# A change to a kernel

A Trainium2 kernel in Tile. Each change is traced through the code before it is run; then its result is given, and at the end why.

## The inputs

From the reference program:

~~~python
kernel_name = 'mk_flamingo_gated_d2_seqx_r2_d0c4ad'
~~~

The reference program's inputs, by name, type and shape:

~~~text
x: float32 [4, 1024, 1024]
ctx_2048: float32 [4, 1024, 1024]
g_xattn: float32 [2]
g_ffn: float32 [2]
L0_ffn_weight: float32 [1024, 1024]
L0_ffn_norm_weight: float32 [1024]
L1_ffn_router_w: float32 [1024, 8]
L1_ffn_Wa: float32 [8, 1024, 128]
L1_ffn_Wb: float32 [8, 128, 1024]
~~~

## The kernel

This version passes the check below. Parts that the changes do not touch are left out, as marked.

~~~python
import math
from contextlib import ExitStack
import concourse.bass as bass
import concourse.tile as tile
from concourse import bass_isa, mybir
from concourse.ap import dram_disjoint_views
from concourse.masks import make_identity, make_upper_triangular
from concourse._compat import with_exitstack
F32 = mybir.dt.float32
BF16 = mybir.dt.bfloat16
I32 = mybir.dt.int32
U32 = mybir.dt.uint32
# ... lines 13 to 16 left out
PSUM = bass.MemoryType.PSUM
DRAM = bass.MemoryType.DRAM
P = 128
D = 1024
NB = D // P
HALF = 512
NE = 8
TOP_K = 2
NC = 2 * NE
ORDERED = {
    mybir.EngineType.PE, mybir.EngineType.DVE, mybir.EngineType.Activation, mybir.EngineType.Pool,
}
W_COL, K_COL, B_COL, XW = D, D + 2, D + 3, D + 4
# ... lines 30 to 38 left out
MAGIC = 1.5 * 2.0**23
# ... lines 40 to 42 left out
def flamingo_kernel(
# ... lines 44 to 48 left out
    g_xattn: bass.AP,
    g_ffn: bass.AP,
    w_t: bass.AP,
    gamma: bass.AP,
    w_router: bass.AP,
    wa: bass.AP,
    wb: bass.AP,
    out: bass.AP,
):
    nc = tc.nc
    B, S, _ = x.shape
    NT = B * S // P
    TPB = S // P
# ... lines 62 to 64 left out
    const = ctx.enter_context(tc.tile_pool(name="const", bufs=1))
    small = ctx.enter_context(tc.tile_pool(name="small", bufs=4))
    dram = ctx.enter_context(tc.tile_pool(name="dram", bufs=1, space=DRAM))
    ident = const.tile([P, P], F32, name="ident")
    make_identity(nc, ident)
# ... lines 70 to 76 left out
    nc.gpsimd.memset(neg_magic, -MAGIC)
# ... lines 78 to 84 left out
    nc.sync.dma_start(gamma_sb, gamma.partition_broadcast(P))
    mean_all = const.tile([P, NT], F32, name="mean_all")
    a_all = const.tile([P, NT], F32, name="a_all")
    amax_all = const.tile([P, NT], F32, name="amax_all")
    w0T = const.tile([P, NB, D], BF16, name="w0T")
    w_scale = const.tile([P, 1], F32, name="w_scale")
    NTOK = NT * P
    LIST = NTOK // P
# ... lines 93 to 98 stand in the diff
    x1_dram = [dram.tile([P, D], F32, name=f"x1_{t}", tag=f"x1_{t}") for t in range(NT)]
    def power(dst, src, exponent):
        nc.gpsimd.tensor_tensor(dst, src, exponent, ALU.pow)
    def mean_var(src, name):
        st = small.tile([P, 2, 6], F32, tag="st", name=f"st_{name}")
        for j in range(2):
            nc.vector.bn_stats(st[:, j, :], src[:, j * HALF : (j + 1) * HALF])
        mv = small.tile([P, 2], F32, tag="mv", name=f"mv_{name}")
        nc.vector.bn_aggr(mv, st.rearrange("p a b -> p (a b)"))
        return mv
    def rsqrt_var(mv, name):
        ve = small.tile([P, 1], F32, tag="ve", name=f"ve_{name}")
        nc.vector.tensor_scalar(ve, mv[:, 1:2], LN_EPS, None, ALU.add)
# ... lines 112 to 114 left out
    def normalize(dst, src, mv, rstd, name, scale=1.0):
        if scale != 1.0:
            k = small.tile([P, 1], F32, tag="lnk", name=f"lnk_{name}")
            nc.vector.tensor_scalar(k, rstd, scale, None, ALU.mult)
        else:
            k = rstd
        nb = small.tile([P, 1], F32, tag="lnb", name=f"lnb_{name}")
        nc.vector.tensor_scalar(nb, mv[:, 0:1], k, -1.0, ALU.mult, ALU.mult)
        nc.scalar.activation(dst, src, AF.Identity, bias=nb, scale=k)
    def cols(k):
        return slice(k * P, (k + 1) * P)
    with ExitStack() as s1:
        w1 = s1.enter_context(tc.tile_pool(name="w1", bufs=2))
        wqp = s1.enter_context(tc.tile_pool(name="wqp", bufs=4))
        ps_t = s1.enter_context(tc.tile_pool(name="ps_t", bufs=2, space=PSUM))
        ps_m = s1.enter_context(tc.tile_pool(name="ps_m", bufs=3, space=PSUM))
# ... lines 131 to 133 left out
        NH = HALF // P
# ... lines 135 to 137 left out
        def total(src, name, mean=None, func=AF.Copy):
            tot = small.tile([P, 1], F32, tag=f"tot{func == AF.Copy}", name=f"tot_{name}")
            if mean is None:
                nc.scalar.activation(junk(), src, func, accum_out=tot)
# ... lines 142 to 144 left out
        class Fp8:
            def scales(self, amax, eps):
# ... lines 147 to 149 left out
                self.up = small.tile([P, NB], F32, tag=f"up{name[0]}", name=f"up_{name}")
# ... lines 151 to 154 left out
                self.down = small.tile([P, NB], F32, tag=f"down{name[0]}", name=f"down_{name}")
# ... lines 156 to 178 left out
        class Media(Fp8):
            def __init__(self, t):
                self.t, self.name = t, f"w{t}"
# ... lines 182 to 184 left out
            def range(self):
                rmax = small.tile([P, NB], F32, tag="rmaxw", name=f"rmax_{self.name}")
                nc.vector.tensor_reduce(
                    rmax, self.c.rearrange("p (b k) -> p b k", k=P), AX.X, ALU.max,
                    apply_absolute_value=True,
                )
                self.amax = small.tile([P, NB], F32, tag="bmax", name=f"bmax_{self.name}")
                nc.gpsimd.partition_all_reduce(self.amax, rmax, P, RED.max)
# ... lines 193 to 195 left out
            def quantize(self):
                self.scales(self.amax, W_EPS)
                self.round(self.c, self.size)
                b, hf, j = self.t // TPB, self.t % TPB // NH, self.t % NH
                if j == 0:
                    wqs[b, hf] = wqp.tile([P, NB, HALF], F32, tag="wq", name=f"wq_{b}_{hf}")
# ... lines 202 to 209 left out
        class Rows(Fp8):
            def __init__(self, t):
                self.t, self.name = t, f"x{t}"
# ... lines 213 to 227 left out
            def normalize(self):
                t = self.t
                nb = small.tile([P, 1], F32, tag="nba", name=f"nb_a{t}")
                nc.vector.tensor_scalar(nb, self.mu, self.rstd, -1.0, ALU.mult, ALU.mult)
                self.h = w1.tile([P, D], F32, tag="h", name=f"h_{t}")
                nc.scalar.activation(self.h, self.x, AF.Identity, bias=nb, scale=self.rstd)
                self.size = w1.tile([P, D], BF16, tag="sizex", name=f"size_{self.name}")
                nc.scalar.activation(self.size, self.x, AF.Abs, bias=nb, scale=self.rstd)
            def range(self):
                self.amax = small.tile([P, NB], F32, tag="amaxx", name=f"amax_{self.name}")
                nc.vector.tensor_reduce(
                    self.amax, self.h.rearrange("p (b k) -> p b k", k=P), AX.X, ALU.max,
                    apply_absolute_value=True,
                )
# ... lines 242 to 247 left out
            def transpose(self):
                self.pt = []
                for g in range(2):
                    pt = ps_t.tile([P, 4, P], F32, tag="pt", name=f"ptx_{self.t}_{g}")
                    for j in range(4):
                        nc.tensor.transpose(pt[:, j, :], self.hd[:, 4 * g + j, :], ident)
                    self.pt.append(pt)
            def take(self):
                self.hT = w1.tile([P, NB, P], F32, tag="hT", name=f"hT_{self.t}")
                for g in range(2):
                    nc.scalar.copy(self.hT[:, 4 * g : 4 * g + 4, :], self.pt[g])
# ... lines 259 to 325 left out
        rows = [Rows(t) for t in range(NT)]
# ... lines 327 to 329 left out
        def step(t):
            near, new, ahead, past = (at(rows, t + i) for i in (1, 2, 3, -1))
# ... lines 332 to 372 left out
            last = t - (NT - TPB)
# ... lines 374 to 389 left out
        with tc.manual_schedule(engines=ORDERED):
# ... lines 391 to 406 left out
            for t in range(1, TPB):
# ... lines 408 to 414 left out
                if t == 2:
                    stats(rows[1])
                elif t == 3:
                    rows[2].load()
                    rows[3].load()
                elif t == 5:
                    rows[1].range()
                    rows[1].quantize()
                    stats(rows[2])
            for t in range(NT):
                step(t)
            rows[NT - 1].residual()
            rows[NT - 1].spread()
            rows[NT - 1].factor()
            rows[NT - 1].extreme()
# ... lines 430 to 437 left out
    aq_all = const.tile([P, NT], F32, name="aq_all")
# ... lines 439 to 442 left out
    before = const.tile([P, P], BF16, name="before")
    make_upper_triangular(nc, before, 1.0, diag=False)
    ones16 = const.tile([P, P], BF16, name="ones16")
    nc.gpsimd.memset(ones16, 1.0)
    unit_i = const.tile([P, NU], I32, name="unit_i")
    nc.gpsimd.iota(unit_i, pattern=[[1, NU]], base=0, channel_multiplier=0)
    unit_f = const.tile([P, NU], F32, name="unit_f")
    nc.vector.tensor_copy(unit_f, unit_i)
    class_f = unit_f[:, 0:NC]
    token = const.tile([P, NT], I32, name="token")
    nc.gpsimd.iota(token, pattern=[[P, NT]], base=0, channel_multiplier=1)
    seen = const.tile([P, NC], BF16, name="seen")
    nc.gpsimd.memset(seen, 0.0)
# ... lines 456 to 468 stand in the diff
    )
    nc.sync.dma_start(list_dram[NROW : NROW + 1, :], nowhere[0:1, 0:P])
    zero = w2.tile([P, XW], F32, tag="u", name="zero", bufs=1)
# ... lines 472 to 478 stand in the diff
        nc.sync.dma_start(xs[t][:, 0:D], x1_dram[t])
    def load_keys(t):
        kvs[t] = w2.tile([P, D], F32, tag="kv", name=f"kv_{t}")
        nc.sync.dma_start(kvs[t], mr[t])
    def load_values(t):
        vTs[t] = w2.tile([P, NB, P], F32, tag="vT", name=f"vT_{t}")
        nc.sync.dma_start(vTs[t].rearrange("p k j -> p (k j)"), vr[t])
    def load_router():
        nc.sync.dma_start(wr_sb, w_router.rearrange("(k p) e -> p k e", p=P))
    def load_expert(e):
        nc.sync.dma_start(wa_sb[:, e, :, :], wa[e].rearrange("(k p) r -> p k r", p=P))
    def halves(hf):
        return slice(hf * HALF, (hf + 1) * HALF)
    class BitLinear:
        def __init__(self, t):
            self.t, self.x = t, xs[t][:, 0:D]
        def scale(self):
            t = self.t
            self.u = w2.tile([P, D], F32, tag="u", name=f"u2_{t}", bufs=1)
            nc.vector.scalar_tensor_tensor(
                self.u, self.x, mean_all[:, t : t + 1], gamma_sb, ALU.subtract, ALU.mult
# ... lines 500 to 505 left out
        def quantize(self):
            nc.vector.tensor_scalar(self.u, self.u, QN, MAGIC, ALU.max, ALU.add)
            self.q = w2.tile([P, D], BF16, tag="q16", name=f"q16_{self.t}", bufs=1)
            nc.scalar.activation(self.q, self.u, AF.Identity, bias=neg_magic)
        def transpose(self):
            self.pt = ps_t.tile([P, NB, P], BF16, tag="pt", name=f"ptq_{self.t}")
            for k in range(NB):
                nc.tensor.transpose(self.pt[:, k, :], self.q[:, k * P : (k + 1) * P], ident16)
            self.qT = w2.tile([P, NB, P], BF16, tag="qT16", name=f"qT16_{self.t}", bufs=1)
            nc.scalar.copy(self.qT, self.pt)
        def product(self, hf):
            cols = halves(hf)
            po = ps_a.tile([P, HALF], F32, tag="acc", name=f"f0_{self.t}_{hf}")
            for k in range(NB):
                nc.tensor.matmul(
                    po, self.qT[:, k, :], w0T[:, k, cols],
                    start=(k == 0), stop=(k == NB - 1),
                )
            self.po = po
        def add(self, hf):
            cols = halves(hf)
            nc.vector.scalar_tensor_tensor(
                self.x[:, cols], self.po, f0_scale, self.x[:, cols], ALU.mult, ALU.add
            )
        def moments(self):
            self.mv = mean_var(self.x, f"c{self.t}")
            self.rstd = rsqrt_var(self.mv, f"c{self.t}")
# ... lines 533 to 538 left out
        def queries(self):
            t = self.t
            qs[t] = w2.tile([P, D], F32, tag="q", name=f"q_{t}")
            nc.scalar.activation(qs[t], self.x, AF.Identity, bias=self.nb, scale=self.k)
    class Softmax:
        def __init__(self, t, mb):
            self.t, self.mb, self.name = t, mb, f"{t}_{mb}"
        def scores(self):
            t, mb, kv = self.t, self.mb, kvs[self.t]
            sc = ps_s.tile([P, D], F32, tag="sc", name=f"sc_{self.name}")
            for nh in range(2):
                nc.tensor.matmul(
                    sc[:, halves(nh)], qs[t][:, mb * P : (mb + 1) * P], kv[:, halves(nh)],
# ... lines 552 to 554 left out
            nc.vector.tensor_reduce(nmax, sc, AX.X, ALU.max, negate=True)
            self.rden = small.tile([P, 1], F32, tag="rden", name=f"rden_{self.name}")
            self.e = w2.tile([P, D], F32, tag="e", name=f"e_{self.name}", bufs=3)
            self.den = small.tile([P, 1], F32, tag="den", name=f"den_{self.name}")
            nc.scalar.activation(self.e, sc, AF.Exp, bias=nmax, accum_out=self.den)
        def total(self):
            nc.vector.reciprocal(self.rden, self.den)
        def weights(self):
            nc.scalar.activation(self.e, self.e, AF.Copy, scale=self.rden)
# ... lines 564 to 576 stand in the diff
                            eT[32 * q : 32 * q + 32, i, :, :],
                            sq[32 * i : 32 * i + 32, q, :, :, :].rearrange(
                                "a k j b -> a k (j b)"
                            ),
                        )
                eTs[t, hf] = eT
    sqs, eTs, avs = {}, {}, {}
    def attend(t, hf, piece):
        if piece == 0:
            avs[t] = ps_v.tile([P, HALF], F32, tag="av", name=f"av_{t}_{hf}")
        eT, po = eTs[t, hf], avs[t]
        for k in (2 * piece, 2 * piece + 1):
            nc.tensor.matmul(
                po.rearrange("p (j i b) -> p j i b", j=4, i=4),
                vTs[t][:, k, :],
                eT[:, :, k, :].rearrange("p i (j b) -> p j i b", j=4),
                start=(k == 0), stop=(k == NB - 1),
            )
    def attended(t, hf):
        cols, x = halves(hf), xs[t]
        nc.vector.scalar_tensor_tensor(
            x[:, cols], avs[t], tg_x1, x[:, cols], ALU.mult, ALU.add
        )
    class Route:
        def __init__(self, t):
            self.t, self.x = t, xs[t]
        def moments(self):
            t = self.t
            self.mv = mean_var(self.x, f"d{t}")
            ve = small.tile([P, 1], F32, tag="ve", name=f"ve_d{t}")
            nc.vector.tensor_scalar(ve, self.mv[:, 1:2], LN_EPS, None, ALU.add)
            self.rstd = self.x[:, K_COL : K_COL + 1]
            power(self.rstd, ve, neg_half)
            self.nrm = small.tile([P, 1], F32, tag="nrm", name=f"nrm_{t}")
            nc.gpsimd.tensor_scalar(
                self.nrm, self.mv[:, 1:2], self.rstd, self.rstd, ALU.mult, ALU.mult
            )
            power(self.nrm, self.nrm, half_c)
            nc.gpsimd.tensor_scalar(
                self.nrm, self.nrm, math.sqrt(D), NORM_EPS, ALU.mult, ALU.max
            )
        def normalize(self):
            t = self.t
            nb = self.x[:, B_COL : B_COL + 1]
            nc.vector.tensor_scalar(nb, self.mv[:, 0:1], self.rstd, -1.0, ALU.mult, ALU.mult)
            self.h = w2.tile([P, D], F32, tag="h", name=f"hm_{t}", bufs=1)
            nc.scalar.activation(
                self.h, self.x[:, 0:D], AF.Identity, bias=nb, scale=self.rstd
            )
        def transpose(self, g):
            if g == 0:
                self.hT = w2.tile([P, NB, P], F32, tag="mT", name=f"hmT_{self.t}", bufs=1)
            self.pt = ps_t.tile([P, 4, P], F32, tag="pt", name=f"pt_hmT_{self.t}_{g}")
            for j in range(4):
                k = 4 * g + j
                nc.tensor.transpose(
                    self.pt[:, j, :], self.h[:, k * P : (k + 1) * P], ident
                )
        def take(self, g):
            nc.scalar.copy(self.hT[:, 4 * g : 4 * g + 4, :], self.pt)
        def logits(self):
            self.pr = ps_a.tile([P, NE], F32, tag="acc", name=f"pr_{self.t}")
            for k in range(NB):
                nc.tensor.matmul(
                    self.pr, self.hT[:, k, :], wr_sb[:, k, :],
                    start=(k == 0), stop=(k == NB - 1),
                )
        def softmax(self):
            t = self.t
            nc.vector.reciprocal(self.nrm, self.nrm)
            lg = small.tile([P, NE], F32, tag="lg", name=f"lg_{t}")
            nc.vector.tensor_scalar(lg, self.pr, self.nrm, None, ALU.mult)
            lmax = small.tile([P, 1], F32, tag="lmax", name=f"lmax_{t}")
            nc.vector.tensor_reduce(lmax, lg, AX.X, ALU.max, negate=True)
            self.pe = small.tile([P, NE], F32, tag="pe", name=f"pe_{t}")
            self.den = small.tile([P, 1], F32, tag="rsum", name=f"rsum_{t}")
            nc.scalar.activation(self.pe, lg, AF.Exp, bias=lmax, accum_out=self.den)
        def choose(self):
# ... lines 655 to 659 left out
            idx = small.tile([P, 8], U32, tag="idx", name=f"idx_{t}")
            nc.vector.max_index(idx, top, pe)
            idf = small.tile([P, TOP_K], F32, tag="idf", name=f"idf_{t}")
            nc.vector.tensor_copy(idf, idx[:, 0:TOP_K])
            wsum = small.tile([P, 1], F32, tag="wsum", name=f"wsum_{t}")
            nc.vector.tensor_tensor(wsum, top[:, 0:1], top[:, 1:2], ALU.add)
# ... lines 666 to 668 left out
            nc.vector.tensor_scalar(rw[:, 2:3], top[:, 0:1], wsum, tg_f1, ALU.mult, ALU.mult)
            i0, i1 = idf[:, 0:1], idf[:, 1:2]
            rise = small.tile([P, 2], F32, tag="rise", name=f"rise_{t}")
            nc.gpsimd.tensor_scalar(rise[:, 0:1], i0, i1, None, ALU.is_lt)
            nc.gpsimd.tensor_scalar(rise[:, 1:2], i0, i1, None, ALU.is_gt)
            kept = small.tile([P, 2], F32, tag="kept", name=f"kept_{t}")
            nc.gpsimd.tensor_scalar(kept, rw[:, 0:2], rise[:, 0:1], None, ALU.mult)
# ... lines 676 to 682 stand in the diff
            nc.gpsimd.tensor_scalar(self.cls[:, 1:2], i0, i1, float(NE), ALU.max, ALU.add)
        def classify(self):
            self.oh = small.tile([P, NC], BF16, tag="oh", name=f"oh_{self.t}")
            for i in range(TOP_K):
                part = slice(i * NE, (i + 1) * NE)
                nc.vector.tensor_scalar(
                    self.oh[:, part], class_f[:, part], self.cls[:, i : i + 1], None,
                    ALU.is_equal,
                )
        def count(self):
            self.pk = ps_t.tile([P, NC], F32, tag="pt", name=f"pk_{self.t}")
            nc.tensor.matmul(self.pk, ones16, seen, start=True, stop=False)
            nc.tensor.matmul(self.pk, before, self.oh, start=False, stop=True)
        def enlist(self):
            t = self.t
            ahead = small.tile([P, NC], F32, tag="ahead", name=f"ahead_{t}")
            nc.vector.tensor_tensor(ahead, self.pk, self.oh, ALU.mult)
            nc.vector.tensor_tensor(seen, seen, self.oh, ALU.add)
            rank = small.tile([P, TOP_K], F32, tag="rank", name=f"rank_{t}")
            nc.vector.tensor_reduce(
                rank, ahead.rearrange("p (i e) -> p i e", i=TOP_K), AX.X, ALU.add
            )
            self.slot = small.tile([P, TOP_K], I32, tag="slot", name=f"slot_{t}")
            nc.vector.scalar_tensor_tensor(
                self.slot, self.cls, float(NTOK), rank, ALU.mult, ALU.add
            )
        def send(self):
# ... lines 710 to 716 stand in the diff
                )
    def step(t, mb, before):
        now = Softmax(t, mb) if 0 <= t < NT else None
        lin, lin2 = lins.get(t + 1), lins.get(t + 2)
        done = t - 1 if 0 < t <= NT else None
        route, listed = routes.get(t - 2), routes.get(t - 3)
        if route and mb == 3:
            route.transpose(0)
            route.take(0)
        if now:
            now.scores()
        if before:
            before.turn()
        if now:
            now.total()
            now.weights()
        if mb == 0:
            if listed:
                listed.count()
            if route:
                attended(t - 2, 1)
                route.moments()
        elif mb == 1:
            if lin:
                lin.product(1)
            if route:
                route.normalize()
            if listed:
                listed.enlist()
            if lin2:
                lin2.scale()
        elif mb == 2:
            if listed:
                listed.send()
            if lin:
                lin.add(1)
            if lin2:
                lin2.clip()
        elif mb == 3:
            if route:
                route.transpose(1)
                route.take(1)
            if lin:
                lin.moments()
        elif mb == 4:
            if done is not None:
                attended(done, 0)
            if lin2:
                lin2.quantize()
        elif mb == 5:
# ... lines 767 to 769 left out
            if route:
                route.softmax()
        elif mb == 6:
            if route:
                route.choose()
        elif mb == 7:
            if route:
                route.classify()
            if lin2:
                lin2.add(0)
        if done is not None:
            attend(done, mb // 4, mb % 4)
            if mb == 7:
                routes[done] = Route(done)
        if mb == 4 and route:
            route.logits()
        elif mb == 5 and lin2:
            lin2.transpose()
        elif mb == 6 and lin2:
            lin2.product(0)
        if mb == 0 and 0 <= t < NT:
            load_values(t)
        if mb == 2 and t + 3 < NT:
            load_rows(t + 3)
            lins[t + 3] = BitLinear(t + 3)
        if mb == 3 and 0 <= t + 1 < NT:
            load_keys(t + 1)
        if mb == 4 and t == 0:
            load_router()
# ... lines 799 to 942 stand in the diff
                )
# ... lines 944 to 987 stand in the diff
]
_OUTS = [((4, 1024, 1024), "float32")]
def kernel(**inputs):
    import numpy as _np
    import concourse.bacc as _bacc
    import concourse.tile as _tile
    from concourse import mybir as _mybir
# ... lines 995 to 1001 left out
    for name in _INS:
        a = _np.ascontiguousarray(inputs[name])
        arrays[f"in_{name}_dram"] = a
        args.append(
            nc.dram_tensor(
                f"in_{name}_dram", a.shape, _mybir.dt.from_np(a.dtype), kind="ExternalInput"
            ).ap()
        )
    for i, (shape, dtype) in enumerate(_OUTS):
        dt = _mybir.dt.from_np(_np.dtype(dtype))
        args.append(nc.dram_tensor(f"out_{i}_dram", shape, dt, kind="ExternalOutput").ap())
# ... lines 1013 to 1016 left out
~~~

## The check

Each version is built for the chip and then run in the instruction-level simulator with its race detector on. The run must end, and the outputs must be finite and agree with the reference within bounds. A version can fail by a data race, a semaphore race, a deadlock, NaN or inf, wrong values, a read of memory that it has not written, or a refusal by the build. The simulator fills memory that was never written with NaN and refuses most reads of bytes that still belong to an earlier tile. Tile gives a tile its slot at its first write; tiles of one tag take their slots in the order in which the code first writes them, while other ready work may be reordered; a deadlock over slots is found when the kernel is built.

## Change 1, to the kernel above

~~~diff
--- before.py
+++ after.py
@@ -93,6 +93,9 @@
     NROW = NC * LIST
     NS = (NTOK + (NE - 1) * (P - 1)) // P
     NU = 2 * NS
+    LATE = 3
+    EARLY = 12
+    assert EARLY <= ((NT - LATE) * P - (NE - 1) * (P - 1)) // P
     x3_dram = dram.tile([NTOK + 1, XW], F32, name="x3")
     x4_dram = dram.tile([NTOK + 1, D], F32, name="x4")
     list_dram = dram.tile([NROW + 1, P], I32, name="lists")
@@ -456,13 +459,15 @@
     wts = ctx.enter_context(tc.tile_pool(name="wts", bufs=1))
     wa_sb = wts.tile([P, NE, NB, P], F32, name="wa_sb")
     wr_sb = wts.tile([P, NB, NE], F32, name="wr_sb")
-    s2 = ExitStack()
-    w2 = s2.enter_context(tc.tile_pool(name="w2", bufs=2))
-    ps_s = s2.enter_context(tc.tile_pool(name="ps_s", bufs=2, space=PSUM))
-    ps_t = s2.enter_context(tc.tile_pool(name="ps_t2", bufs=1, space=PSUM))
-    ps_v = s2.enter_context(tc.tile_pool(name="ps_v", bufs=2, space=PSUM))
-    ps_a = s2.enter_context(tc.tile_pool(name="ps_a", bufs=1, space=PSUM))
-    nowhere = w2.tile([P, NROW], I32, tag="sq", name="nowhere")
+    eT_wb = wts.tile([P, 2, NE // 2 * D], F32, name="eT_wb")
+    eT_all = eT_wb.rearrange("p h (i k j) -> p h i k j", i=4, k=NB)
+    wb_sb = eT_wb.rearrange("p h (e d) -> p (h e) d", d=D)
+    w2 = ctx.enter_context(tc.tile_pool(name="w2", bufs=2))
+    ps_s = ctx.enter_context(tc.tile_pool(name="ps_s", bufs=2, space=PSUM))
+    ps_t = ctx.enter_context(tc.tile_pool(name="ps_t2", bufs=1, space=PSUM))
+    ps_v = ctx.enter_context(tc.tile_pool(name="ps_v", bufs=2, space=PSUM))
+    ps_a = ctx.enter_context(tc.tile_pool(name="ps_a", bufs=1, space=PSUM))
+    nowhere = w2.tile([P, NROW], I32, tag="kv", name="nowhere")
     nc.gpsimd.memset(nowhere, NTOK)
     nc.sync.dma_start(
         list_dram[0:NROW, :].rearrange("(p a) b -> p (a b)", p=P), nowhere
@@ -472,7 +477,10 @@
     nc.gpsimd.memset(zero, 0.0)
     nc.sync.dma_start(x3_dram[NTOK : NTOK + 1, :], zero[0:1, :])
     nc.sync.dma_start(x4_dram[NTOK : NTOK + 1, :], zero[0:1, 0:D])
-    lists = dram_disjoint_views(list_dram, TOP_K)
+    lists = dram_disjoint_views(list_dram, 2 * TOP_K)
+    x3_parts = dram_disjoint_views(x3_dram, 2)
+    def late(t):
+        return int(t >= NT - LATE)
     xs, kvs, qs, vTs = {}, {}, {}, {}
     def load_rows(t):
         xs[t] = w2.tile([P, XW], F32, tag="x", name=f"y_{t}", bufs=6)
@@ -564,13 +572,16 @@
         def turn(self):
             t, hf, j = self.t, self.mb // 4, self.mb % 4
             if j == 0:
-                sqs[t] = w2.tile([P, 4, NB, 4, 32], F32, tag="sq", name=f"sq_{t}_{hf}")
+                sq = w2.tile([P, 4, XW], F32, tag="sq", name=f"sq_{t}_{hf}")
+                sqs[t] = sq.rearrange("p i m -> p (i m)")[:, 0 : 4 * D].rearrange(
+                    "p (q k j b) -> p q k j b", q=4, k=NB, j=4
+                )
             sq = sqs[t]
             nc.vector.transpose(
                 sq[:, :, :, j, :], self.e.rearrange("p (k q a) -> p q k a", k=NB, q=4)
             )
             if j == 3:
-                eT = w2.tile([P, 4, NB, P], F32, tag="eT", name=f"eT_{t}_{hf}")
+                eT = eT_all[:, hf]
                 for i in range(4):
                     for q in range(4):
                         nc.sync.dma_start(
@@ -676,7 +687,7 @@
             moved = small.tile([P, 2], F32, tag="moved", name=f"moved_{t}")
             nc.gpsimd.tensor_scalar(moved, rw[:, 1:3], rise[:, 1:2], None, ALU.mult)
             nc.gpsimd.tensor_tensor(self.x[:, W_COL : W_COL + 2], kept, moved, ALU.add)
-            nc.sync.dma_start(x3_dram[t * P : (t + 1) * P, :], self.x)
+            nc.sync.dma_start(x3_parts[late(t)][t * P : (t + 1) * P, :], self.x)
             self.cls = small.tile([P, TOP_K], F32, tag="cls", name=f"cls_{t}")
             low = self.cls[:, 0:1]
             nc.gpsimd.tensor_scalar(low, i0, i1, None, ALU.min)
@@ -710,7 +721,7 @@
             t = self.t
             for i in range(TOP_K):
                 nc.gpsimd.indirect_dma_start(
-                    lists[i].rearrange("r c -> (r c)").unsqueeze(1),
+                    lists[2 * late(t) + i].rearrange("r c -> (r c)").unsqueeze(1),
                     bass.IndirectOffsetOnAxis(ap=self.slot[:, i : i + 1], axis=0),
                     token[:, t : t + 1],
                     None,
@@ -799,144 +810,186 @@
         elif mb == 4 and 0 < t <= NE:
             load_expert(t - 1)
         return now
-    lins, now, routes = {}, None, {}
-    load_rows(0)
-    lins[0] = BitLinear(0)
-    with tc.manual_schedule(engines=ORDERED):
-        for t in range(-2, NT + 3):
-            for mb in range(NB):
-                now = step(t, mb, now)
-    s2.close()
-    plan = ctx.enter_context(tc.tile_pool(name="plan", bufs=1))
-    wb_sb = plan.tile([P, NE, D], F32, name="wb_sb")
-    for e in range(NE):
-        nc.sync.dma_start(wb_sb[:, e, :], wb[e])
-    idx = plan.tile([P, NU], I32, name="idx")
-    experts = plan.tile([1, NU], I32, name="experts")
-    with ExitStack() as s3:
-        p3 = s3.enter_context(tc.tile_pool(name="p3", bufs=1))
-        ps_p = s3.enter_context(tc.tile_pool(name="ps_p", bufs=1, space=PSUM))
-        def column(name, n=1, dtype=F32, rows=NC):
-            return p3.tile([rows, n], dtype, name=name)
-        upto = column("upto", NC, BF16)
-        make_upper_triangular(nc, upto, 1.0, diag=True)
-        nc.gpsimd.memset(upto[0:NE, NE:NC], 0.0)
-        row_i = column("row_i", dtype=I32, rows=NU)
-        nc.gpsimd.iota(row_i, pattern=[[1, 1]], base=0, channel_multiplier=1)
-        row_f = column("row_f", rows=NU)
-        nc.vector.tensor_copy(row_f, row_i)
-        kind_i, expert_i = column("kind_i", dtype=I32), column("expert_i", dtype=I32)
-        nc.vector.tensor_scalar(kind_i, row_i[0:NC, :], 3, None, ALU.arith_shift_right)
-        nc.vector.tensor_scalar(expert_i, row_i[0:NC, :], NE - 1, None, ALU.bitwise_and)
-        kind = column("kind")
-        nc.vector.tensor_copy(kind, kind_i)
-        vals = column("vals", 3)
-        nc.vector.tensor_copy(vals[:, 1:2], expert_i)
-        nc.vector.memset(vals[:, 2:3], 1.0)
-        count = ps_p.tile([NC, 1], F32, name="count")
-        nc.tensor.matmul(count, seen, ones16[:, 0:1], start=True, stop=True)
-        units = column("units")
-        nc.vector.tensor_scalar(
-            units, count, 1.0 / P, (P - 1) / (2.0 * P), ALU.mult, ALU.add
-        )
-        nc.vector.tensor_scalar(units, units, MAGIC, MAGIC, ALU.add, ALU.subtract)
-        units16 = column("units16", dtype=BF16)
-        nc.vector.tensor_copy(units16, units)
-        ends_ps = ps_p.tile([NC, 1], F32, name="ends_ps")
-        nc.tensor.matmul(ends_ps, upto, units16, start=True, stop=True)
-        ends = column("ends")
-        nc.vector.scalar_tensor_tensor(ends, kind, float(NS), ends_ps, ALU.mult, ALU.add)
-        starts = column("starts")
-        nc.vector.tensor_tensor(starts, ends, units, ALU.subtract)
-        nc.vector.tensor_scalar(
-            vals[:, 0:1], row_f[0:NC, :], float(LIST), starts, ALU.mult, ALU.subtract
-        )
-        of = column("of", NU)
-        nc.vector.tensor_scalar(of, unit_f[0:NC, :], starts, None, ALU.is_ge)
-        nc.vector.scalar_tensor_tensor(
-            of, unit_f[0:NC, :], ends, of, ALU.is_lt, ALU.mult
-        )
-        er = ps_p.tile([1, NU], F32, name="er")
-        nc.tensor.matmul(er, vals[:, 1:2], of, start=True, stop=True)
-        nc.vector.tensor_copy(experts, er)
-        got = ps_p.tile([NU, 3], F32, name="got")
-        nc.tensor.matmul(got, of, vals, start=True, stop=True)
-        rest = column("rest", rows=NU)
-        nc.vector.tensor_scalar(rest, row_f, float(NROW), None, ALU.subtract)
-        base = column("base", rows=NU)
-        nc.vector.tensor_copy(base, got[:, 0:1])
-        rows_f = column("rows_f", rows=NU)
-        nc.vector.scalar_tensor_tensor(rows_f, got[:, 2:3], rest, base, ALU.mult, ALU.add)
-        rows = column("rows", dtype=I32, rows=NU)
-        nc.vector.tensor_scalar(rows, rows_f, float(NROW), None, ALU.add)
-        lists_i = column("lists_i", P, I32, rows=NU)
-        nc.gpsimd.indirect_dma_start(
-            lists_i, None, list_dram[:, :], bass.IndirectOffsetOnAxis(ap=rows[:, :1], axis=0)
-        )
-        lists_f = column("lists_f", P, rows=NU)
-        nc.vector.tensor_copy(lists_f, lists_i)
-        pl = ps_p.tile([P, NU], F32, name="pl")
-        nc.tensor.transpose(pl, lists_f, ident[0:NU, 0:NU])
-        nc.vector.tensor_copy(idx, pl)
-    w3 = ctx.enter_context(tc.tile_pool(name="w3", bufs=2))
-    ps_d = ctx.enter_context(tc.tile_pool(name="ps_d", bufs=2, space=PSUM))
-    ps_t3 = ctx.enter_context(tc.tile_pool(name="ps_t3", bufs=2, space=PSUM))
-    ps_u = ctx.enter_context(tc.tile_pool(name="ps_u", bufs=2, space=PSUM))
+    plans = ctx.enter_context(tc.tile_pool(name="plans", bufs=1))
+    upto = plans.tile([NC, NC], BF16, name="upto")
+    make_upper_triangular(nc, upto, 1.0, diag=True)
+    nc.gpsimd.memset(upto[0:NE, NE:NC], 0.0)
+    row_i = plans.tile([P, 1], I32, name="row_i")
+    nc.gpsimd.iota(row_i, pattern=[[1, 1]], base=0, channel_multiplier=1)
+    row_f = plans.tile([P, 1], F32, name="row_f")
+    nc.vector.tensor_copy(row_f, row_i)
+    kind = plans.tile([NC, 1], F32, name="kind")
+    nc.vector.tensor_scalar(kind, row_f[0:NC, :], float(NE), None, ALU.is_ge)
+    expert = plans.tile([NC, P], F32, name="expert")
+    nc.gpsimd.memset(expert, 0.0)
+    nc.vector.scalar_tensor_tensor(
+        expert[:, 0:1], kind, -float(NE), row_f[0:NC, :], ALU.mult, ALU.add
+    )
+    nc.vector.tensor_scalar(expert, expert, expert[:, 0:1], None, ALU.add)
+    nc.vector.scalar_tensor_tensor(
+        expert[:, 0:1], kind, -float(NE), row_f[0:NC, :], ALU.mult, ALU.add
+    )
+    class Plan:
+        def __init__(self, name, n, classes, earlier=None):
+            self.name, self.n, self.nc, self.earlier = name, n, classes, earlier
+            self.idx = self.tile("idx", P, n, I32)
+            self.experts = self.tile("experts", 1, n, I32)
+        def tile(self, name, rows, cols=1, dtype=F32):
+            return plans.tile([rows, cols], dtype, name=f"{name}_{self.name}")
+        def measure(self):
+            n, e = self.nc, self.earlier
+            count = ps_a.tile([n, 1], F32, tag="acc", name=f"count_{self.name}")
+            nc.tensor.matmul(count, seen[:, 0:n], ones16[:, 0:1], start=True, stop=True)
+            half = (P - 1) / (2.0 * P)
+            u = self.tile("units", n)
+            nc.vector.tensor_scalar(u, count, 1.0 / P, half if e else -half, ALU.mult, ALU.add)
+            nc.vector.tensor_scalar(u, u, MAGIC, MAGIC, ALU.add, ALU.subtract)
+            if e:
+                nc.vector.tensor_tensor(u[0 : e.nc, :], u[0 : e.nc, :], e.taken, ALU.subtract)
+            self.units = u
+            self.units16 = self.tile("units16", n, dtype=BF16)
+            nc.vector.tensor_copy(self.units16, u)
+        def place(self):
+            n, e = self.nc, self.earlier
+            ends_ps = ps_a.tile([n, 1], F32, tag="acc", name=f"ends_ps_{self.name}")
+            nc.tensor.matmul(ends_ps, upto[0:n, 0:n], self.units16, start=True, stop=True)
+            ends, starts = self.tile("ends", n), self.tile("starts", n)
+            nc.vector.scalar_tensor_tensor(
+                ends, kind[0:n, :], float(NS - EARLY), ends_ps, ALU.mult, ALU.add
+            )
+            nc.vector.tensor_tensor(starts, ends, self.units, ALU.subtract)
+            self.vals = self.tile("vals", n, 2)
+            nc.vector.memset(self.vals[:, 1:2], 1.0)
+            nc.vector.tensor_scalar(
+                self.vals[:, 0:1], row_f[0:n, :], float(LIST), starts, ALU.mult, ALU.subtract
+            )
+            if e:
+                nc.vector.tensor_tensor(
+                    self.vals[0 : e.nc, 0:1], self.vals[0 : e.nc, 0:1], e.taken, ALU.add
+                )
+            self.of = self.tile("of", n, self.n)
+            nc.vector.tensor_scalar(self.of, unit_f[0:n, 0 : self.n], starts, None, ALU.is_ge)
+            nc.vector.scalar_tensor_tensor(
+                self.of, unit_f[0:n, 0 : self.n], ends, self.of, ALU.is_lt, ALU.mult
+            )
+            if not e:
+                first = self.tile("first", n)
+                nc.vector.tensor_scalar(first, starts, float(self.n), None, ALU.min)
+                self.taken = self.tile("taken", n)
+                nc.vector.tensor_scalar(
+                    self.taken, ends, float(self.n), first, ALU.min, ALU.subtract
+                )
+        def find(self):
+            n, m = self.nc, self.n
+            er = ps_a.tile([P, m], F32, tag="acc", name=f"er_{self.name}")
+            nc.tensor.matmul(er, expert[0:n, :], self.of, start=True, stop=True)
+            nc.vector.tensor_copy(self.experts, er[0:1, :])
+            if not self.earlier:
+                self.wrow = self.tile("wrow", P, m, I32)
+                nc.vector.tensor_scalar(self.wrow, er, float(P), row_f, ALU.mult, ALU.add)
+            got = ps_a.tile([m, 2], F32, tag="acc", name=f"got_{self.name}")
+            nc.tensor.matmul(got, self.of, self.vals, start=True, stop=True)
+            rest, base = self.tile("rest", m), self.tile("base", m)
+            nc.vector.tensor_scalar(rest, row_f[0:m, :], float(NROW), None, ALU.subtract)
+            nc.vector.tensor_copy(base, got[:, 0:1])
+            rows_f = self.tile("rows_f", m)
+            nc.vector.scalar_tensor_tensor(rows_f, got[:, 1:2], rest, base, ALU.mult, ALU.add)
+            rows = self.tile("rows", m, dtype=I32)
+            nc.vector.tensor_scalar(rows, rows_f, float(NROW), None, ALU.add)
+            self.lists = self.tile("lists_i", m, P, I32)
+            src = list_dram if self.earlier else lists[0]
+            nc.gpsimd.indirect_dma_start(
+                self.lists, None, src[:, :], bass.IndirectOffsetOnAxis(ap=rows[:, :1], axis=0)
+            )
+        def list(self):
+            m = self.n
+            lists_f = self.tile("lists_f", m, P)
+            nc.vector.tensor_copy(lists_f, self.lists)
+            pl = ps_t.tile([P, m], F32, tag="pt", name=f"pl_{self.name}")
+            nc.tensor.transpose(pl, lists_f, ident[0:m, 0:m])
+            nc.vector.tensor_copy(self.idx, pl)
+    early = Plan("early", EARLY, NE)
+    rest = Plan("rest", NU - EARLY, NC, early)
     out_rows = out.rearrange("b s d -> (b s) d")
+    wb_rows = wb.rearrange("e r d -> (e r) d")
     sums = dram_disjoint_views(x4_dram, NS) + dram_disjoint_views(out_rows, NS)
+    arena = {}
     class Unit:
         def __init__(self, s):
             self.s, self.i = s, s // NS
+            self.plan, self.j = (early, s) if s < EARLY else (rest, s - EARLY)
         def spots(self):
-            return bass.IndirectOffsetOnAxis(ap=idx[:, self.s : self.s + 1], axis=0)
+            return bass.IndirectOffsetOnAxis(ap=self.plan.idx[:, self.j : self.j + 1], axis=0)
         def gather(self):
-            self.x = w3.tile([P, XW], F32, tag="xg", name=f"xg_{self.s}", bufs=12)
-            nc.gpsimd.indirect_dma_start(self.x, None, x3_dram[:, :], self.spots())
+            j = self.j % 10
+            if self.plan is early or j < 6:
+                self.x = w2.tile([P, XW], F32, tag="x", name=f"xg_{self.s}", bufs=6)
+            else:
+                self.x = arena["x"][:, j - 6, :]
+            src = x3_parts[0] if self.plan is early else x3_dram
+            nc.gpsimd.indirect_dma_start(self.x, None, src[:, :], self.spots())
             self.to = self.x[:, 0:D]
         def resume(self):
             if self.i:
-                self.to = w3.tile([P, D], F32, tag="to", name=f"to_{self.s}", bufs=3)
+                tag = ("vT", "vT", "mT")[self.s % 3]
+                bufs = 1 if tag == "mT" else 2
+                self.to = w2.tile([P, D], F32, tag=tag, name=f"to_{self.s}", bufs=bufs)
                 nc.gpsimd.indirect_dma_start(self.to, None, x4_dram[:, :], self.spots())
         def normalize(self):
-            self.h = w3.tile([P, D], F32, tag="hg", name=f"hg_{self.s}", bufs=3)
+            self.h = w2.tile([P, D], F32, tag="kv", name=f"hg_{self.s}")
             nc.scalar.activation(
                 self.h, self.x[:, 0:D], AF.Identity,
                 bias=self.x[:, B_COL : B_COL + 1], scale=self.x[:, K_COL : K_COL + 1],
             )
         def transpose(self):
             s = self.s
-            self.hT = w3.tile([P, NB, P], F32, tag="hgT", name=f"hgT_{s}")
-            for g in range(2):
-                pt = ps_t3.tile([P, 4, P], F32, tag="pt", name=f"pt_hg_{s}_{g}")
+            self.hT = w2.tile([P, NB, P], F32, tag="q", name=f"hgT_{s}")
+            if self.plan is early:
+                pt = ps_s.tile([P, NB, P], F32, tag="sc", name=f"pt_hg_{s}")
+                pts = [pt[:, 0:4, :], pt[:, 4:8, :]]
+            else:
+                pts = [
+                    pool.tile([P, 4, P], F32, tag=tag, name=f"pt_hg_{s}_{tag}")
+                    for pool, tag in ((ps_t, "pt"), (ps_a, "acc"))
+                ]
+            for g, pt in enumerate(pts):
                 for j in range(4):
                     k = 4 * g + j
                     nc.tensor.transpose(pt[:, j, :], self.h[:, k * P : (k + 1) * P], ident)
                 nc.scalar.copy(self.hT[:, 4 * g : 4 * g + 4, :], pt)
         def choose(self):
-            s = self.s
-            self.e = nc.vector.value_load(experts[0:1, s : s + 1], min_val=0, max_val=NE - 1)
-            self.wa = w3.tile([P, NB, P], F32, tag="wag", name=f"wag_{s}")
+            j = self.j
+            self.e = nc.vector.value_load(
+                self.plan.experts[0:1, j : j + 1], min_val=0, max_val=NE - 1
+            )
+            self.wa = arena["w"][:, self.s % 2, 0:D].rearrange("p (k r) -> p k r", k=NB)
             nc.vector.tensor_copy(
-                self.wa.rearrange("p k r -> p (k r)"),
+                arena["w"][:, self.s % 2, 0:D],
                 wa_sb[:, bass.ds(self.e, 1), :, :].rearrange("p o k r -> p (o k r)"),
             )
+            self.wb = arena["w"][:, 2 + self.s % 2, 0:D]
         def fetch(self):
-            self.wb = w3.tile([P, D], F32, tag="wbg", name=f"wbg_{self.s}")
-            nc.vector.tensor_copy(
-                self.wb, wb_sb[:, bass.ds(self.e, 1), :].rearrange("p o d -> p (o d)")
-            )
+            if self.plan is early:
+                nc.gpsimd.indirect_dma_start(
+                    self.wb, None, wb_rows,
+                    bass.IndirectOffsetOnAxis(ap=early.wrow[:, self.j : self.j + 1], axis=0),
+                )
+            else:
+                nc.vector.tensor_copy(
+                    self.wb, wb_sb[:, bass.ds(self.e, 1), :].rearrange("p o d -> p (o d)")
+                )
         def down(self):
             s = self.s
-            po = ps_d.tile([P, P], F32, tag="dn", name=f"dn_{s}")
+            po = ps_v.tile([P, P], F32, tag="av", name=f"dn_{s}")
             for k in range(NB):
                 nc.tensor.matmul(
                     po, self.wa[:, k, :], self.hT[:, k, :],
                     start=(k == 0), stop=(k == NB - 1),
                 )
-            self.yT = w3.tile([P, P], F32, tag="ygT", name=f"ygT_{s}")
+            self.yT = w2.tile([P, P], F32, tag="yT", name=f"ygT_{s}")
             nc.scalar.copy(self.yT, po)
         def up(self):
-            po = ps_u.tile([P, D], F32, tag="up", name=f"up_{self.s}")
+            po = ps_s.tile([P, D], F32, tag="sc", name=f"up_{self.s}")
             for hf in range(2):
                 nc.tensor.matmul(
                     po[:, halves(hf)], self.yT, self.wb[:, halves(hf)], start=True, stop=True
@@ -944,44 +997,129 @@
             self.po = po
         def finish(self):
             s, i = self.s, self.i
-            o = w3.tile([P, D], F32, tag="og", name=f"og_{s}", bufs=3)
+            o = w2.tile([P, D], F32, tag="e", name=f"og_{s}", bufs=3)
             nc.vector.scalar_tensor_tensor(
                 o, self.po, self.x[:, W_COL + i : W_COL + i + 1], self.to, ALU.mult, ALU.add
             )
             nc.gpsimd.indirect_dma_start(
-                sums[s], self.spots(), o, None,
-                bounds_check=NTOK - 1, oob_is_err=False,
+                sums[s], self.spots(), o, None, bounds_check=NTOK - 1, oob_is_err=False,
             )
     us = [Unit(s) for s in range(NU)]
-    AHEAD = 10
+    def nothing():
+        pass
+    def tail(before):
+        t = NT - 1
+        last = routes[t - 1]
+        before.turn()
+        arena["w"] = w2.tile([P, 4, XW], F32, tag="sq", name="arena_w")
+        attended(t - 1, 1)
+        last.moments()
+        attend(t, 0, 0)
+        attend(t, 0, 1)
+        last.normalize()
+        us[2].gather()
+        attend(t, 0, 2)
+        last.transpose(0)
+        last.take(0)
+        attend(t, 0, 3)
+        last.transpose(1)
+        last.take(1)
+        attended(t, 0)
+        arena["x"] = w2.tile([P, 4, XW], F32, tag="sq", name="arena_x")
+        attend(t, 1, 0)
+        last.logits()
+        us[0].normalize()
+        us[1].normalize()
+        attend(t, 1, 1)
+        last.softmax()
+        us[0].choose()
+        us[1].choose()
+        us[0].fetch()
+        attend(t, 1, 2)
+        last.choose()
+        attend(t, 1, 3)
+        last.classify()
+        attended(t, 1)
+        for e in range(NE):
+            nc.sync.dma_start(wb_sb[:, e, :], wb[e])
+        routes[t] = Route(t)
+        routes[t].moments()
+        us[0].transpose()
+        last.count()
+        last.enlist()
+        last.send()
+        us[1].transpose()
+        us[0].down()
+        routes[t].normalize()
+        us[2].normalize()
+    def hooks(s):
+        h = [nothing] * 4
+        r = routes[NT - 1]
+        if s == 0:
+            h[3] = lambda: (r.transpose(0), r.take(0))
+        elif s == 1:
+            h[1] = lambda: (r.transpose(1), r.take(1))
+            h[3] = r.logits
+        elif s == 2:
+            h[0] = r.softmax
+            h[1] = r.choose
+            h[3] = r.classify
+        elif s == 3:
+            h[1] = lambda: (r.count(), r.enlist(), r.send())
+            h[2] = rest.measure
+        elif s == 4:
+            h[1] = rest.place
+            h[3] = rest.find
+        elif s == 6:
+            h[1] = rest.list
+        return h
+    lins, now, routes = {}, None, {}
+    load_rows(0)
+    lins[0] = BitLinear(0)
     with tc.manual_schedule(engines=ORDERED):
-        for u in us[0:AHEAD]:
-            u.gather()
-        for u in us[0:3]:
-            u.normalize()
-        for u in us[0:2]:
-            u.choose()
-            u.transpose()
-        us[0].down()
-        us[0].fetch()
+        for t in range(-2, NT):
+            for mb in range(NB):
+                now = step(t, mb, now)
+                if t == NT - 1:
+                    if mb == 3:
+                        early.measure()
+                    elif mb == 4:
+                        early.place()
+                    elif mb == 5:
+                        early.find()
+                    elif mb == 7:
+                        early.list()
+                        us[0].gather()
+                        us[1].gather()
+        tail(now)
+        done = 3
         for s, u in enumerate(us):
-            if s + AHEAD < NU:
-                us[s + AHEAD].gather()
+            begin, first, second, end = hooks(s)
+            begin()
+            ahead = s + 4 if s < EARLY else min(s + 9, done + 2)
+            for a in us[done : ahead]:
+                a.gather()
+            done = max(done, min(ahead, NU))
+            if s + 1 < NU and us[s + 1].plan is early:
+                us[s + 1].fetch()
             if s + 1 < NU and s != NS - 1:
                 us[s + 1].resume()
             if s == NS:
                 u.resume()
             if s + 1 < NU:
                 us[s + 1].down()
+            first()
             if s + 2 < NU:
                 us[s + 2].choose()
                 us[s + 2].transpose()
+            second()
             if s + 3 < NU:
                 us[s + 3].normalize()
-            if s + 1 < NU:
+            if s + 1 < NU and us[s + 1].plan is rest:
                 us[s + 1].fetch()
             u.up()
             u.finish()
+            end()
 _INS = [
     "x", "ctx_2048", "ctx_2048_t", "g_xattn", "g_ffn", "L0_ffn_weight_t", "L0_ffn_norm_weight",
     "L1_ffn_router_w", "L1_ffn_Wa", "L1_ffn_Wb",
~~~

### Trace

**Step 1. The hunks, in order.**
- Constants: LATE=3, EARLY=12 and an assert. With B=4 and S=1024: NT=32, NTOK=4096, LIST=32, NROW=512, NS=4985//128=38, NU=76.
- Pools: `eT_wb` goes into `wts` (64 KiB per partition) and holds both eT and wb_sb. `w2` and the PSUM pools now live to the end. `nowhere` moves to tag "kv".
- Views: four list views, two x3 views, `late(t)`.
- `turn`: "sq" grows to [P,4,XW], and eT becomes a half of `eT_all`.
- `choose`/`send`: the x3 store and list scatter go through views picked by `late(t)`.
- Planning: class `Plan` (measure, place, find, list) uses PSUM tag "acc" in `ps_a` (bufs=1) and "pt".
- - `Unit`: buffers move to tags x, kv, q, e, vT, mT, yT, sc, av, pt and acc, and to two arenas under "sq".
- Driver: the loop ends at t=31 instead of t=34. Early planning is woven into t=31, then come `tail` and `hooks`.

**Step 2. Constants and PSUM.** The assert needs 12 <= (29*128-889)//128 = 2823//128 = 22, which holds. Banks: ps_s 2 x 4 KiB = 4, ps_t 1, ps_v 2, ps_a 1, total 8 of 8. The former ps_d, ps_t3 and ps_u are gone, so PSUM fits. The SBUF total cannot be formed from the printed lines.

**Step 3. Are the early counts right?** `early.measure()` follows step(31,3). `listed` at t=31 is `routes.get(28)`, whose `enlist` ran at mb=1, so `seen` covers tiles 0 to 28, 29 tiles. late(28)=int(28>=29)=0, which matches view 0. Rounding: 128k/128-127/256 gives k-0.496, rounded to k; 128k+127 gives k+0.496, rounded to k. That is a floor, so only full rows are taken. Late scatters append behind them, in other rows, and the lists[0] read touches no late bytes.

**Step 4. Row arithmetic.** `upto` is a prefix sum with the cross-kind block zeroed. vals = 32c-starts, and row = u-512+32c-start+512 = 32c+(u-start), correct. For `rest`, the kind-1 offset is 38-12=26, and unit s=38 has j=26, equal. `taken` shifts both units and rows. `expert` column 0 is doubled by the in-place add, then rewritten by the following `scalar_tensor_tensor`; columns 1 to 127 hold row mod 8. `wrow` = 128e+p matches `wb_rows`.

**Step 5. The "acc" slot while early planning runs.** `ps_a` has one buffer. At t=31, `route = routes.get(29)`, which exists: `routes[done] = Route(done)` ran at t=30, mb=7 with done=29. Uses of "acc" in code order:
- After step(31,3): `count_early`, read by the DVE at once inside `measure`. It closes there.
- In step(31,4): `if mb == 4 and route: route.logits()` writes `pr_29` on the PE.
- After step(31,4): `early.place()` allocates `ends_ps_early` and issues `nc.tensor.matmul(ends_ps, upto[0:n, 0:n], self.units16, ...)`. Then the DVE issues `scalar_tensor_tensor(ends, kind[0:n, :], ..., ends_ps, ...)`.
- In step(31,5): `route.softmax()` issues on the DVE `tensor_scalar(lg, self.pr, self.nrm, None, ALU.mult)`, the read of `pr_29`.

Can `ends_ps` get its slot before that read? The only buffer is held by `pr_29` until its last reader finishes, and that reader is in softmax. Can the DVE reach softmax first? The loop is inside `tc.manual_schedule(engines=ORDERED)`, with PE and DVE both in ORDERED, so the DVE order is place's `ends`, then softmax's `lg`. The `ends` instruction waits for the PE matmul; the matmul waits for the slot; the slot waits for `lg`; `lg` stands behind `ends`. The cycle is closed. Lines 767 to 769 are left out, but they stand in the mb==5 branch and so follow `place`; they cannot bring the read forward.

**Step 6. Is the pattern avoided elsewhere?** `product(0)` at mb=6 is read by `add(0)` at mb=7; `product(1)` at mb=1 by `add(1)` at mb=2; neither has an "acc" writer between. In `tail`, `last.logits()` precedes `last.softmax()` with only ACT normalisations and an attend between. In `hooks`, logits at the end of s=1 is followed by softmax at the beginning of s=2, and early units transpose through "sc". `rest.place` at s=4 comes after that reader. Only the mb=4 placement in t=31 interleaves.

**Step 7. Are all tiles still listed?** Formerly t=32 ran `listed.count()`, `enlist()` and `send()` for routes[29], t=33 for routes[30], t=34 for routes[31]. Now the loop stops at t=31, where `listed` is 28 and `route` is 29. `tail` sets `last = routes[t - 1]`, that is routes[30], and counts only that; `hooks` counts routes[31]. Nothing printed counts or sends routes[29]. Its 128 tokens enter no list, so their `out` rows would never be stored. This is a second fault, certain if the kernel ever ran.

**Step 8. "x" slots.** Six buffers. xg_0 to xg_4 reuse the slots of tiles 26 to 30. At s=2, `us[5].gather()` stands on Pool before `r.choose`, which writes xs[31]. Would it wait on xs[31]? xg_0 has its last reader in `us[0].finish()` at s=0, so a free slot exists and allocation from a free pool takes it. No cycle is needed here.

**Step 9. Arenas.** `arena_w` follows the last `turn` and takes the slot of sq_31_0; `arena_x` takes that of sq_31_1 once its eT DMAs end. The wb loads into `eT_wb` follow every `attend(t, 1, ...)` in code, and tile tracking orders them.

**Step 10. Weighing.** Two faults stand. The missing list of tile 29 would show only in the output. The "acc" cycle between `logits`, `early.place` and `softmax` does not depend on data or timing and is met when slots are assigned, before any value exists. The forecast is that the build reports a deadlock.

Verdict before the run: it deadlocks (chance of passing: 3 in 100).

### Result

The version deadlocked.

~~~text
DeadlockException: Deadlock detected!
Tile ends_ps_early_14392 (needed by I-14393, InstMatmult from kernel.py::855) is waiting for a slot of tag 'acc' of pool 'ps_a' (bufs=1); all of that tag's slots are held by pr_29_14383.
If the tiles on a line above must be live at the same time, raise bufs= for their tag or give some of them another tag.
  line 1151, in kernel: with _tile.TileContext(nc) as tc:
~~~

## Trying a fix

Step 5 found it: `ends_ps_early` of `early.place()` waits for the only `acc` slot of `ps_a`, held by `pr_29`. Placing `early.place()` after the softmax ends that. Step 7 also holds: `routes[29]` still needs `count`, `enlist` and `send`, which `tail` must supply.

~~~diff
--- before.py
+++ after.py
@@ -1012,4 +1012,7 @@
         last = routes[t - 1]
         before.turn()
+        routes[t - 2].count()
+        routes[t - 2].enlist()
+        routes[t - 2].send()
         arena["w"] = w2.tile([P, 4, XW], F32, tag="sq", name="arena_w")
         attended(t - 1, 1)
@@ -1084,7 +1087,7 @@
                     if mb == 3:
                         early.measure()
-                    elif mb == 4:
+                    elif mb == 5:
                         early.place()
-                    elif mb == 5:
+                    elif mb == 6:
                         early.find()
                     elif mb == 7:
~~~

The read of `pr_29` now stands on the DVE before the first use of `ends_ps_early`, and `find` uses "acc" only after `place` has read it. `pk_29` takes "pt" after `pl_early` is copied and is read before `last.transpose(0)`. Tile 29 is counted after `early.measure()`, so the early plan keeps its 29 tiles. No tile or pool grows. The main risk is a fault in the long unit section that the deadlock hid; the printed slot orders look sound. Chance of passing: 80 in 100.

The patched version passed the check.

The run confirms that the cycle is gone and that the kernel passes with tile 29 listed; the patched version was not run on a chip. The patch cures both faults, but neither hunk was tested alone. It gives up one stage of room: `find` now issues its gather at mb=6, with only the mb=7 step before `list`. As the code shows, `place` could also follow `measure` at mb=3, ahead of `logits`.

## Why change 1 failed

The deciding rule is one slot plus a fixed engine order. The given rules hand a tile its slot at its first write, and `ORDERED` fixes both PE and DVE. A tile first written between another tile's write and its last read must wait for that read to get the single slot. Here the read of `pr_29` stands on the DVE behind the read of `ends_ps_early`, which needs that very slot, so the wait never ends. Before the change no printed line wrote an "acc" tile between `route.logits()` and `route.softmax()`, so `bufs=1` sufficed.

The second fault has its own rule: every tile that `choose` and `classify` handle needs one `count`, `enlist` and `send` of its own. The old loop ran to t=34 and gave them to the last three tiles as `listed`. The new loop ends at t=31, so each of those three needs its calls placed by hand: `tail` had them for `routes[30]`, `hooks` for `routes[31]`, and nothing for `routes[29]`.

On a chip. The build stops while the instructions are being ordered, so no program exists and nothing reaches a chip.

The trace in hindsight. The forecast was right, and step 5 decided it, naming the tiles and the DVE order that closes the cycle. Step 1 is false in "64 KiB per partition": `eT_wb` is [P, 2, 4096] in F32, 2 × 4096 × 4 = 32768 bytes, or 32 KiB. Nothing rested on it.

Of the two faults, the failing run settles step 5's only. Step 7's second fault, `routes[29]` never counted or sent, follows from the printed code but was not run, because the build stopped first. The patched version lists that tile in `tail` and passes; no run left those three calls out while the cycle was cured. Step 5 leaned lightly on the left-out lines of the mb=5 branch, which cannot bring the read ahead of `place`.

To carry over. When new work is woven into a manually ordered loop and borrows a tag with one buffer, list that tag's writes and last reads in code order. The last read of the existing tile must not stand, in the fixed order of its engine or through other waits, behind an instruction that needs the new tile; if it does not, the new tile's first write simply waits for that read. When the loop is also cut short, list the calls that the dropped turns made and find each one again.
